# A change to a kernel

A Trainium2 kernel in raw Bass. Each change is traced through the code before it is run; then its result is given, and at the end why.

## The inputs

From the reference program:

~~~python
kernel_name = 'mk_seq_preln_d2_jaxref_r4_3c6320'
~~~

The reference program's inputs, by name, type and shape:

~~~text
L0_attn_x: float32 [16, 512, 256]
L0_attn_Wq: float32 [256, 256]
L0_attn_bq: float32 [256]
L0_attn_Wk: float32 [256, 256]
L0_attn_Wv: float32 [256, 256]
L0_attn_bv: float32 [256]
L0_attn_Wo: float32 [256, 256]
L0_attn_bo: float32 [256]
L0_ffn_w1_w: float32 [1024, 256]
L0_ffn_w1_s: float32 [1024]
L0_ffn_w2_w: float32 [1024, 256]
L0_ffn_w2_s: float32 [1024]
L0_ffn_h1_w: float32 [1024, 1024]
L0_ffn_h1_s: float32 [1024]
L0_ffn_h2_w: float32 [1024, 1024]
L0_ffn_h2_s: float32 [1024]
L0_ffn_w3_w: float32 [256, 1024]
L0_ffn_w3_s: float32 [256]
L1_attn_w_q: float32 [256, 256]
L1_attn_b_q: float32 [256]
L1_attn_w_k: float32 [256, 256]
L1_attn_b_k: float32 [256]
L1_attn_w_v: float32 [256, 256]
L1_attn_b_v: float32 [256]
L1_attn_w_out: float32 [256, 256]
L1_attn_b_out: float32 [256]
L1_ffn_weight: float32 [256, 256]
L1_ffn_aux_weight1: float32 [256, 256]
L1_ffn_aux_weight2: float32 [256, 256]
L1_ffn_bias: float32 [256]
~~~

## The kernel

This version passes the check below. Parts that the changes do not touch are left out, as marked.

~~~python
from collections import namedtuple
from contextlib import ExitStack
import numpy as np
import concourse.bass as bass
from concourse import mybir
F32 = mybir.dt.float32
F32R = mybir.dt.float32r
U16 = mybir.dt.uint16
I32 = mybir.dt.int32
ALU = mybir.AluOpType
ACT = mybir.ActivationFunctionType
AX = mybir.AxisListType
P = 128
D = 256
KD = D // P
HID = 1024
KH = HID // P
S = 512
NB = S // P
T = 16
HEAD = 16
HT = S // 2
HB = HT // P
PAIRS = KH // 2
SLOTS = 4
WHOLES = 2
RING = 4
EPS = 1e-5
LOOK = 2048
SQUARED = 768
SQ = 32
STATS = {"ln_stats": 3, "ln_pow": 1}
ADDS = {
# ... lines 34 to 48 left out
    "DNO": {"xn_ready": NB},
    "T": {"turned": 1, "xt_hi_ready": 2, "xt_lo_ready": 2},
    "AKV": {"att_fill": 1, "k_silu": 1, "phik_ready": 1},
    "AQ": {"att_fill": 2, "phiq_hi": 2, "phiq_ready": 2},
# ... lines 53 to 71 left out
RING_OF = {"": "att_fill", "a": "att_fill", "n": "att_fill", "c": "att_fill", "d": "ffn_fill"}
NOT_SEMAPHORES = {"ffn_fill", "att_fill", "a_tile"}
LATE = "ln_stats ln_pow xn_ready key_bias bias_added turned xt_hi_ready xt_lo_ready v_hi_ready z_hi_ready row_max exp_bias prob_hi_ready inverse tanh_done out_ready".split()
def own_name(name, who):
    return "late_" + name if who == "d" and name in LATE else name
def added(step):
    kind, number, who = step
    adds = ADDS[f"{kind}{number}" if kind in ("FOLD", "TAKE") else kind]
    return {RING_OF[who] if name == "att_fill" else own_name(name, who): n for name, n in adds.items()}
def steps_from(plan):
    steps = []
    for word in plan.split():
        who, _, name = word.rpartition(":")
        kind = name.rstrip("0123456789")
        digits = name[len(kind):]
        steps.append((kind, int(digits) if digits else 0, who))
    return steps
PLAN = steps_from("""
# ... lines 90 to 93 left out
def only(*whose):
    return [s for s in PLAN if s[2] in whose]
CHECKED = ["w12", "h1", "h2", "w3"]
def total(steps):
    out = {}
    for s in steps:
        for name, n in added(s).items():
            out[name] = out.get(name, 0) + n
    return out
LOOKS = [2 * KD * HID // LOOK, KH * HID // LOOK, KH * HID // LOOK, KH * D // LOOK]
Own = namedtuple("Own", "ring own xn turned xt qz kv_b values prob_t cq sm")
class Counts:
    def __init__(self, start, rate=None, it=None):
        self.now, self.rate, self.it = dict(start), rate or {}, it
        self.seen = {}
    def value(self, name, k=0):
        v = self.now.get(name, 0) + k
        r = self.rate.get(name, 0)
        return v if self.it is None or not r else self.it * r + v
    def bank(self, ring, k):
        v = self.now.get(ring, 0) + k
        n, r = v // RING + 1, self.rate.get(ring, 0) // RING
        return v % RING, (n if self.it is None or not r else self.it * r + n)
    def ago(self, ring, kind, j, late=False):
        return self.seen[kind, j, late].get(ring, 0) - self.now.get(ring, 0)
    def ahead(self, step):
        self.seen[step[0], step[1], step[2] == "d"] = dict(self.now)
        for name, n in added(step).items():
            self.now[name] = self.now.get(name, 0) + n
STAGE_OF = {"AST": "A", "BST": "B", "CST": "C", "DST": "C"}
def stage_of(step):
    return "E" if step[2] == "d" else STAGE_OF[step[0]]
def before(value):
    return None if isinstance(value, int) and value <= 1 else value - 1
PROLOGUE = steps_from("""
    a:AST a:ANO a:AB PREP a:T a:AKV0 SCALE a:AKV1 a:AKV2 a:AKV3 a:AS a:AQ a:AM LOOK00 a:AO
    n:BST0 LOOK01 n:BNO0 n:BT0 CHECK0""")
FIRST = steps_from("""
# ... lines 132 to 134 left out
BODY = PLAN
LAST = steps_from("""
    U0 U1 U2 U3 G0 G1 G2 G3 H0 H1 BST1 BNO1 H2 H3 BT1 W0 U0 U1 U2 U3 G0 G1 G2 G3 H0 H1 c:CST c:CNO H2 c:T H3 c:CB W1""")
TAIL = steps_from("""
# ... lines 139 to 141 left out
def build(nc, a):
    with ExitStack() as ctx:
        def sb(name, shape, dt=F32):
            return ctx.enter_context(nc.sbuf_tensor(name, shape, dt))
        def sem(name):
            return ctx.enter_context(nc.semaphore(name))
        banks = {r: [ctx.enter_context(nc.psum_tensor(f"{r}_{b}", [P, 512], F32)) for b in range(RING)]
# ... lines 149 to 156 left out
        def hi_lo(name, shape):
            return [sb(f"{name}_{part}", shape, F32R) for part in ("hi", "lo")]
# ... lines 159 to 185 left out
        xn = sb("xn", [P, NB, D])
        silu_q = xn[:].rearrange("p (k b) d -> p k (b d)", k=KD)
        xt = hi_lo("xt", [P, KD, S])
        qz_hi = sb("qz_hi", [P, KD, S], F32R)
        turned_at = -(-nc.sbuf_base // 32) * 32
        qz = [qz_hi, sb("qz_lo", [P, KD, S], F32R)]
        turned = nc.alloc_sbuf_tensor_at("turned", [P, KD, S], F32, offset=turned_at)
        kv_b = sb("kv_b", [P, NB, D])
        m_parts = sb("m_parts", [P, 2, KD, D], F32R)
# ... lines 195 to 213 left out
        raw_q, raw_k, raw_v, raw_out = (x[:, 2 + n // 2, 2 * (n % 2):2 * (n % 2) + 2, :] for n in range(4))
        raw_f, raw_a1, raw_a2, t1 = (staged[:, n] for n in range(4))
        bk_wide, bv_wide = (raw_a1[:, n].rearrange("p (k n) -> p k n", k=KD) for n in range(KD))
        late_squares = kv_b[:].rearrange("p a d -> p (a d)")
        def late(name, shape, at, dt=F32R):
            return nc.alloc_sbuf_tensor_at(f"late_{name}", shape, dt, offset=late_at + 4 * at)
        late_xn = late("xn", [P, NB, D], 0, F32)
        late_kv_b = late("kv_b", [P, NB, D], NB * D, F32)
        late_xt, late_qz, late_values = ([late(f"{name}_{part}", shape, (2 + 2 * n + k) * NB * D)
                                          for k, part in enumerate(("hi", "lo"))]
                                         for n, (name, shape) in enumerate((("xt", [P, KD, S]), ("qz", [P, KD, S]),
                                                                            ("values", [P, NB, D]))))
        late_turned = late("turned", [P, KD, S], 5 * NB * D, F32)
        late_prob_t = [late(f"prob_t_{part}", [P, NB, P], 8 * NB * D + n * NB * P) for n, part in enumerate(("hi", "lo"))]
        early = Own("att_fill", "", xn, turned, xt, qz, kv_b, values, prob_t, cq, sm)
        own_of = {"a": early, "c": early, "": early, "n": early,
                  "d": Own("ffn_fill", "late_", late_xn, late_turned, late_xt, late_qz, late_kv_b, late_values, late_prob_t, late_cq, late_sm)}
        full = {r: [sem(f"{r}_full{b}") for b in range(RING)] for r in banks}
        taken = {r: [sem(f"{r}_taken{b}") for b in range(RING)] for r in banks}
        names = sorted({n for increments in ADDS.values() for n in increments} - NOT_SEMAPHORES) + ["late_" + n for n in LATE]
        s = {n: sem(n) for n in names}
        x_loaded, x_stored = [sem(f"x_loaded{n}") for n in range(SLOTS)], sem("x_stored")
        a_loaded, c_loaded, small_loaded = sem("a_loaded"), sem("c_loaded"), sem("small_loaded")
        w_bounced = [sem(f"{n}_bounced") for n in CHECKED]
        w_loaded = [[sem(f"{n}_loaded{half}") for half in range(2)] for n in CHECKED]
        consts, wide, all_checked = sem("consts"), sem("wide"), sem("all_checked")
        start = {}
        phases = []
        for steps in (PROLOGUE, FIRST):
            phases.append(dict(start))
            for n, k in total(steps).items():
                start[n] = start.get(n, 0) + k
        phases.append(dict(start))
        rate = total(BODY)
        for n, k in rate.items():
            start[n] = start.get(n, 0) + k * (T - 2)
        phases.append(dict(start))
        for n, k in total(LAST).items():
            start[n] = start.get(n, 0) + k
        phases.append(dict(start))
        def steps_of(part, steps, counts, slots):
            for step in steps:
                part(step, counts, slots)
                counts.ahead(step)
        def walk_first(part):
            beginning = Counts(phases[0])
            steps_of(part, PROLOGUE, beginning, {"a": 0, "n": 0})
            steps_of(part, FIRST, beginning, {"": 0, "a": 1, "n": 1})
        def walk_rest(part):
            straight = Counts(phases[2])
            for it in range(T - 2):
                straight.seen = {}
                steps_of(part, BODY, straight, {"c": it % SLOTS, "": (it + 1) % SLOTS,
                                                "a": (it + 2) % SLOTS, "n": (it + 2) % SLOTS})
            straight.seen = {}
            steps_of(part, LAST, straight, {"c": (T - 2) % SLOTS, "": (T - 1) % SLOTS})
            steps_of(part, TAIL, straight, {"c": (T - 2) % SLOTS, "d": (T - 1) % SLOTS})
        def walk_rest_looped(eng, part):
            with nc.Fori(0, T - 2, engines=[eng.engine], hint_back_edge=True) as it:
                steps_of(part, BODY, Counts(phases[2], rate, it),
                         {"c": eng.snap(it % SLOTS), "": eng.snap((it + 1) % SLOTS),
                          "a": eng.snap((it + 2) % SLOTS), "n": eng.snap((it + 2) % SLOTS)})
            last = Counts(phases[3])
            steps_of(part, LAST, last, {"c": (T - 2) % SLOTS, "": (T - 1) % SLOTS})
            steps_of(part, TAIL, last, {"c": (T - 2) % SLOTS, "d": (T - 1) % SLOTS})
        def walk(part):
            walk_first(part)
            walk_rest(part)
        def wait(eng, which, value):
            if value is not None and not (isinstance(value, int) and value <= 0):
                eng.wait_ge(which, value)
        def wait_apart(eng, which, value):
            if isinstance(value, int):
                eng.wait_ge(which, value)
            else:
                register = eng.to_reg(value)
                eng.wait_ge(consts, 7)
                eng.wait_ge(which, register)
        def to_fill(eng, c, ring, k):
            b, n = c.bank(ring, k)
            wait(eng, taken[ring][b], before(n))
            return banks[ring][b], full[ring][b]
        def filled(eng, c, ring, k):
            b, n = c.bank(ring, k)
            eng.wait_ge(full[ring][b], n)
            return banks[ring][b], taken[ring][b]
        def wait_taken(eng, c, ring, k):
            b, n = c.bank(ring, k)
            eng.wait_ge(taken[ring][b], n)
        two = lambda bank: bank[:].rearrange("p (a n) -> p a n", a=2)
        four = lambda bank: bank[:].rearrange("p (a n) -> p a n", a=4)
        def landed(j):
            return w_loaded[j // 10][j % 10 * 2 // LOOKS[j // 10]]
        def low_halves(j):
            halves = checked[j // 10].bitcast(U16).rearrange("p (n h) -> p n h", h=2)[:, :, 0]
            piece = halves[:, j % 10 * LOOK:(j % 10 + 1) * LOOK]
            return piece[:, :SQUARED], piece[:, SQUARED:]
        row2 = lambda row: row[:, None, :].broadcast_to([P, 2, D])
        block = ctx.enter_context(nc.Block())
        x_in = a["L0_attn_x"].rearrange("t (b p) d -> t p b d", p=P)
        x_out = a["out"].rearrange("t (b p) d -> t p b d", p=P)
        def km(name):
            return a[name].rearrange("(k p) n -> p k n", p=P)
        @block.sync
        def _(sp):
            sp.dma_start(x[:, 0], x_in[0]).then_inc(x_loaded[0], 16)
            sp.dma_start(raw_wkv[:, :, 0:D], km("wk0T")).then_inc(a_loaded, 16)
            sp.dma_start(raw_wkv[:, :, D:2 * D], km("wv0T")).then_inc(a_loaded, 16)
            sp.dma_start(raw_wq, km("wq0T")).then_inc(a_loaded, 16)
            sp.dma_start(wo[:], km("wo0T")).then_inc(a_loaded, 16)
            sp.dma_start(rows[:, 0:5, :], a["rows"][None].broadcast_to([P, 5, D])).then_inc(small_loaded, 16)
            sp.dma_start(cols[:], a["cols"]).then_inc(small_loaded, 16)
            sp.dma_start(scales[:], a["scales"]).then_inc(small_loaded, 16)
            def bounce(layer, *names):
                for name in names:
                    sp.dma_start(a["scratch_" + name], a[name]).then_inc(w_bounced[layer], 16)
            def land(layer, half, name, tile):
                k = tile.shape[1]
                sp.dma_start(tile.bitcast(F32), a["scratch_" + name].rearrange("(k p) n -> p k n", p=P)[:, :k]
                             if half == 0 else
                             a["scratch_" + name].rearrange("(k p) n -> p k n", p=P)[:, -k:])\
                  .then_inc(w_loaded[layer][half], 16)
            bounce(0, "w1T", "w2T")
            sp.dma_start(x[:, 1], x_in[1]).then_inc(x_loaded[1], 16)
            for tile, name in ((raw_f, "wfT"), (raw_a1, "L1_ffn_aux_weight1"), (raw_q, "L1_attn_w_q"),
                               (raw_k, "L1_attn_w_k"), (raw_v, "L1_attn_w_v"), (raw_out, "woutT"),
                               (raw_a2, "L1_ffn_aux_weight2")):
                sp.dma_start(tile, km(name)).then_inc(c_loaded, 16)
            sp.wait_ge(w_bounced[0], 16 * 2)
            land(0, 0, "w1T", w12[:, 0])
            land(0, 1, "w2T", w12[:, 1])
            bounce(1, "h1T")
            bounce(3, "w3T")
            sp.wait_ge(w_bounced[1], 16)
            land(1, 0, "h1T", h1[:, :KH // 2])
            land(1, 1, "h1T", h1[:, KH // 2:])
            bounce(2, "h2T")
            sp.wait_ge(w_bounced[3], 16)
            land(3, 0, "w3T", w3[:])
            sp.wait_ge(w_bounced[2], 16)
            land(2, 0, "h2T", h2[:, :KH // 2])
            land(2, 1, "h2T", h2[:, KH // 2:])
            c = Counts(phases[0])
            for step in PROLOGUE + FIRST:
                if step[:2] == ("FOLD", 1):
                    wait_taken(sp, c, "att_fill", 0)
                    wait_taken(sp, c, "att_fill", 1)
                c.ahead(step)
            for t in range(2, SLOTS):
                sp.dma_start(x[:, t], x_in[t]).then_inc(x_loaded[t], 16)
            for t in range(T - SLOTS):
                sp.wait_ge(s["out_ready"], t + 1)
                sp.dma_start(x_out[t], x[:, t % SLOTS]).then_inc(x_stored, 16)
                sp.wait_ge(x_stored, 16 * t + 16)
                sp.dma_start(x[:, t % SLOTS], x_in[t + SLOTS]).then_inc(x_loaded[t % SLOTS], 16)
            for t in range(T - SLOTS, T):
                if t == T - 1:
                    sp.wait_ge(s["late_out_ready"], 1)
                else:
                    sp.wait_ge(s["out_ready"], t + 1)
                sp.dma_start(x_out[t], x[:, t % SLOTS]).then_inc(x_stored, 16)
            sp.wait_ge(x_stored, 16 * T)
        @block.gpsimd
        def _(pool):
            pool.memset(ident[:], 0.0).then_inc(consts, 1)
            pool.memset(head_mask[:], 1.0).then_inc(consts, 1)
            pool.memset(ones[:], 1.0).then_inc(consts, 1)
            pool.memset(minus_half[:], -0.5).then_inc(consts, 1)
            pool.wait_ge(consts, 4)
            pool.affine_select(out=ident[:], in_=ident[:], compare_op=ALU.not_equal, fill=1.0, base=0,
                               pattern=[[-1, P]], channel_multiplier=1).then_inc(consts, 1)
            hm = head_mask[:].rearrange("p (g r) -> p g r", r=HEAD)
            pool.affine_select(out=hm, in_=hm, compare_op=ALU.is_ge, fill=0.0, base=0,
                               pattern=[[-HEAD, P // HEAD], [0, HEAD]], channel_multiplier=1).then_inc(consts, 1)
            pool.wait_ge(consts, 6)
            pool.affine_select(out=hm, in_=hm, compare_op=ALU.is_ge, fill=0.0, base=HEAD - 1,
                               pattern=[[HEAD, P // HEAD], [0, HEAD]], channel_multiplier=-1).then_inc(consts, 1)
            def add_bias(c, own, xs, bias_row):
                pool.wait_ge(small_loaded, 16 * 3)
                wait_apart(pool, s[own.own + "xn_ready"], c.value(own.own + "xn_ready"))
                for b in range(0, NB, 2):
                    last = pool.tensor_tensor(xs[:, b:b + 2, :], xs[:, b:b + 2, :], row2(bias_row), ALU.add)
                last.then_inc(s[own.own + "bias_added"], 1)
            def inverse_deviation(c, own, stage, nb):
                wait_apart(pool, s[own.own + "ln_stats"], c.value(own.own + "ln_stats", 3))
                pool.tensor_tensor(rstd_of[stage][:, :nb], var_eps_of[stage][:, :nb], minus_half[:, :nb], ALU.pow)\
                    .then_inc(s[own.own + "ln_pow"], 1)
            def part(step, c, slots):
                kind, j, who = step
                own = own_of[who]
                if kind in STAGE_OF:
                    inverse_deviation(c, own, stage_of(step), HB if kind == "BST" else NB)
                elif kind in ("AB", "CB"):
                    add_bias(c, own, x[:, slots[who]], bo_row if kind == "AB" else bout_row)
                elif kind == "U":
                    n = c.now.get("ffn_ready", 0)
                    pool.wait_ge(s["hi_ready"], c.value("hi_ready", 1))
                    blocks = slice(2 * j, 2 * j + 2)
                    pool.tensor_tensor(act_lo[0][:, blocks], whole[:, n % WHOLES], act_hi[0][:, blocks].bitcast(F32),
                                       ALU.subtract).then_inc(s["ffn_ready"], 1)
                elif kind == "CF":
                    for g in range(2):
                        wait_apart(pool, s[own.own + "tanh_done"], c.value(own.own + "tanh_done", g + 1))
                        xs = x[:, slots[who], 2 * g:2 * g + 2, :]
                        last = pool.tensor_tensor(xs, xs, own.kv_b[:, 2 * g:2 * g + 2, :], ALU.add)
                    last.then_inc(s[own.own + "out_ready"], 1)
            walk(part)
        @block.vector
        def _(dve):
            def statistics(c, own, xs, stage, nb):
                mv = mv_of[stage]
                for b in range(nb):
                    last = dve.bn_stats(st[:, b, :], xs[:, b, :])
                last.then_inc(s[own.own + "ln_stats"], 1)
                wait_apart(dve, s[own.own + "ln_stats"], c.value(own.own + "ln_stats", 1))
                for b in range(nb):
                    last = dve.bn_aggr(mv[:, b, :], st[:, b, :])
                last.then_inc(s[own.own + "ln_stats"], 1)
                dve.wait_ge(s[own.own + "ln_stats"], c.value(own.own + "ln_stats", 2))
                dve.tensor_scalar(var_eps_of[stage][:, :nb], mv[:, :nb, 1], EPS, None, ALU.add)\
                   .then_inc(s[own.own + "ln_stats"], 1)
            def normalise(c, own, xs, out, stage, nb):
                dve.wait_ge(s[own.own + "ln_pow"], c.value(own.own + "ln_pow"))
                for b in range(nb):
                    dve.tensor_scalar(out[:, b, :], xs[:, b, :], mv_of[stage][:, b, 0:1],
                                      rstd_of[stage][:, b:b + 1], ALU.subtract, ALU.mult).then_inc(s[own.own + "xn_ready"], 1)
            def part(step, c, slots):
                kind, j, who = step
                own = own_of[who]
                if kind == "AST":
                    n = c.value("a_tile")
                    dve.wait_ge(x_loaded[n % SLOTS], 16 * (n // SLOTS + 1))
                    statistics(c, own, x[:, slots[who]], "A", NB)
                elif kind == "CST":
                    wait_apart(dve, s["b_done"], c.value("b_done"))
                    statistics(c, own, x[:, slots[who]], stage_of(step), NB)
                elif kind in ("ANO", "CNO", "DNO"):
                    normalise(c, own, x[:, slots[who]], own.xn, "A" if kind == "ANO" else "E" if who == "d" else "C", NB)
                elif kind == "CQ":
                    dve.wait_ge(s[own.own + "xn_ready"], c.value(own.own + "xn_ready"))
                    for b in range(NB):
                        last = dve.tensor_tensor_reduce(own.kv_b[:, b, :], own.xn[:, b, :], u_row, 1.0, 0.0,
                                                        ALU.mult, ALU.add, own.cq[:, 0, b:b + 1])
                    last.then_inc(s[own.own + "key_bias"], 1)
                    dve.wait_ge(s[own.own + "key_bias"], c.value(own.own + "key_bias", 1))
                    dve.tensor_scalar(own.cq[:, 1, :], own.cq[:, 0, :], z_bias[:, KD:KD + 1], None, ALU.add)\
                       .then_inc(s[own.own + "key_bias"], 1)
                elif kind == "DST":
                    b, n = c.bank(own.ring, c.ago(own.ring, "CO", NB - 1, who == "d"))
                    wait_apart(dve, taken[own.ring][b], n)
                    statistics(c, own, x[:, slots[who]], stage_of(step), NB)
                elif kind == "BST":
                    xs = x[:, slots[who]]
                    if j == 0:
                        b, n = c.bank("att_fill", c.ago("att_fill", "AO", 0) + 1)
                        wait_apart(dve, taken["att_fill"][b], n)
                    statistics(c, own, xs[:, HB * j:HB * j + HB], "B", HB)
                elif kind == "BNO":
                    normalise(c, own, x[:, slots[who], HB * j:HB * j + HB], xn_b, "B", HB)
                elif kind == "T":
                    norm = "ANO" if who == "a" else "DNO" if ("DNO", 0, who == "d") in c.seen else "CNO"
                    dve.wait_ge(s[own.own + "xn_ready"],
                                c.value(own.own + "xn_ready", c.ago(own.own + "xn_ready", norm, 0, who == "d") + NB))
                    for there in range(0, P, SQ):
                        for here in range(0, P, SQ):
                            into = own.turned[there:there + SQ].rearrange("p k (b n) -> p b k n", b=NB)
                            last = dve.transpose(into[:, :, :, here:here + SQ],
                                                 own.xn[here:here + SQ].rearrange("p b (k n) -> p b k n", k=KD)
                                                 [:, :, :, there:there + SQ])
                    last.then_inc(s[own.own + "turned"], 1)
                    for k in range(KD):
                        dve.wait_ge(s[own.own + "xt_hi_ready"], c.value(own.own + "xt_hi_ready", k + 1))
                        dve.tensor_tensor(own.xt[1][:, k, :], own.turned[:, k, :], own.xt[0][:, k, :].bitcast(F32),
                                          ALU.subtract).then_inc(s[own.own + "xt_lo_ready"], 1)
                elif kind == "BT":
                    bank, out = filled(dve, c, "ffn_fill", 0)
                    dve.wait_ge(s["bt_hi"], c.value("bt_hi", 1))
                    dve.tensor_tensor(half_lo[:], two(bank), half_hi[:].bitcast(F32), ALU.subtract).then_inc(out, 1)
                elif kind == "U":
                    n = c.now.get("ffn_ready", 0)
                    wait_taken(dve, c, "ffn_fill", 0)
                    bank, out = filled(dve, c, "ffn_fill", 1)
                    wait(dve, s["ffn_ready"], c.value("ffn_ready", 1 - WHOLES))
                    for o in range(2):
                        last = dve.scalar_tensor_tensor(whole[:, n % WHOLES, o, :], two(bank)[:, o, :],
                                                        scales[:, 1, 2 * j + o:2 * j + o + 1],
                                                        gated[:, j % 2, o, :], ALU.mult, ALU.mult)
                    last.then_inc(out, 1)
                    wait_taken(dve, c, "ffn_fill", 1)
                    dve.tensor_copy(act_hi[0][:, 2 * j:2 * j + 2], whole[:, n % WHOLES]).then_inc(s["hi_ready"], 1)
                elif kind in ("G", "H"):
                    n, dst, blocks = c.now.get("ffn_ready", 0), 1 if kind == "G" else 0, slice(2 * j, 2 * j + 2)
                    wait_taken(dve, c, "ffn_fill", 0)
                    dve.tensor_copy(act_hi[dst][:, blocks], whole[:, n % WHOLES]).then_inc(s["hi_ready"], 1)
                    dve.wait_ge(s["hi_ready"], c.value("hi_ready", 1))
                    dve.tensor_tensor(act_lo[dst][:, blocks], whole[:, n % WHOLES], act_hi[dst][:, blocks].bitcast(F32),
                                      ALU.subtract).then_inc(s["ffn_ready"], 1)
                elif kind == "W":
                    bank, out = filled(dve, c, "ffn_fill", 0)
                    dve.tensor_tensor(w_tmp[:], two(bank), row2(s3_row), ALU.mult).then_inc(out, 1)
                    wait_taken(dve, c, "ffn_fill", 0)
                    xs = x[:, slots[who], HB * j:HB * j + HB, :]
                    dve.tensor_tensor(xs, xs, w_tmp[:], ALU.add).then_inc(s["b_done"], 1)
                elif kind == "AKV":
                    if j == 0 and c.it is None:
                        dve.wait_ge(small_loaded, 16 * 3)
                    if j == 0:
                        wait(dve, s[own.own + "out_ready"], c.value(own.own + "out_ready"))
                    dve.wait_ge(s["k_silu"], c.value("k_silu", 1))
                    bank, out = filled(dve, c, "att_fill", 0)
                    dve.tensor_tensor(kv_b[:, j, :], bank[:, D:2 * D], bv_row, ALU.add).then_inc(out, 1)
                    dve.tensor_scalar(xn[:, j, :], xn[:, j, :], 1.0, None, ALU.add).then_inc(s["phik_ready"], 1)
                elif kind == "AQ":
                    for k in range(KD):
                        wait_taken(dve, c, "att_fill", k)
                        dve.tensor_scalar(qz[0][:, k, :], silu_q[:, k, :], 1.0, None, ALU.add)\
                           .then_inc(s["phiq_hi"], 1)
                        dve.wait_ge(s["phiq_hi"], c.value("phiq_hi", k + 1))
                        dve.scalar_tensor_tensor(qz[1][:, k, :], silu_q[:, k, :], 1.0, qz[0][:, k, :].bitcast(F32),
                                                 ALU.add, ALU.subtract).then_inc(s["phiq_ready"], 1)
                elif kind == "SCALE":
                    dve.tensor_scalar(scaled_bq[:], cols[:, 0, :], HEAD ** -0.25, None, ALU.mult).then_inc(wide, 1)
                elif kind == "AS":
                    if c.it is None:
                        dve.wait_ge(consts, 7)
                    bank, out = filled(dve, c, "att_fill", 0)
                    dve.tensor_tensor(kv[:], four(bank)[:, 0:2, :], head_mask[:, None, :].broadcast_to([P, 2, P]),
                                      ALU.mult).then_inc(out, 1)
                elif kind == "AM":
                    bank, out = filled(dve, c, "att_fill", 0)
                    dve.wait_ge(s["m_hi_ready"], c.value("m_hi_ready", 1))
                    dve.tensor_tensor(m_sb[1], two(bank), m_sb[0].bitcast(F32), ALU.subtract).then_inc(out, 1)
                elif kind == "CZ":
                    for k in range(KD):
                        bank, out = filled(dve, c, own.ring, k)
                        dve.wait_ge(s[own.own + "z_hi_ready"], c.value(own.own + "z_hi_ready", k + 1))
                        dve.scalar_tensor_tensor(own.qz[1][:, k, :], bank[:], z_bias[:, k:k + 1],
                                                 own.qz[0][:, k, :].bitcast(F32), ALU.add, ALU.subtract).then_inc(out, 1)
                elif kind == "AO":
                    dve.wait_ge(s[own.own + "bias_added"], c.value(own.own + "bias_added"))
                    for g in range(2):
                        bank, out = filled(dve, c, "att_fill", g)
                        xs = x[:, slots[who], 2 * g:2 * g + 2, :]
                        dve.tensor_tensor(xs, two(bank), xs, ALU.add).then_inc(out, 1)
                elif kind == "CV":
                    for g in range(2):
                        bank, out = filled(dve, c, own.ring, g)
                        dve.wait_ge(s[own.own + "v_hi_ready"], c.value(own.own + "v_hi_ready", g + 1))
                        blocks = slice(2 * g, 2 * g + 2)
                        dve.tensor_tensor(own.values[1][:, blocks, :], two(bank), own.values[0][:, blocks, :].bitcast(F32),
                                          ALU.subtract).then_inc(out, 1)
                elif kind == "CP":
                    bank, out = filled(dve, c, own.ring, 0)
                    dve.wait_ge(s[own.own + "prob_hi_ready"], c.value(own.own + "prob_hi_ready", 1))
                    dve.tensor_tensor(own.prob_t[1][:], four(bank), own.prob_t[0][:].bitcast(F32), ALU.subtract)\
                       .then_inc(out, 1)
                elif kind == "CS":
                    bank, _ = filled(dve, c, own.ring, 0)
                    q = slice(j, j + 1)
                    dve.tensor_reduce(own.sm[:, 0, q], bank[:], AX.X, ALU.max).then_inc(s[own.own + "row_max"], 1)
                    dve.wait_ge(s[own.own + "row_max"], c.value(own.own + "row_max", 1))
                    dve.scalar_tensor_tensor(own.sm[:, 1, q], own.sm[:, 0, q], own.cq[:, 1, q], own.cq[:, 1, q],
                                             ALU.add, ALU.subtract).then_inc(s[own.own + "row_max"], 1)
                    dve.wait_ge(s[own.own + "row_max"], c.value(own.own + "row_max", 2))
                    dve.tensor_scalar(own.sm[:, 2, q], own.sm[:, 1, q], -float(D) ** -0.5, None, ALU.mult)\
                       .then_inc(s[own.own + "exp_bias"], 1)
                elif kind == "CO":
                    q = slice(j, j + 1)
                    bank, out = filled(dve, c, own.ring, 0)
                    dve.reciprocal(own.sm[:, 4, q], own.sm[:, 3, q]).then_inc(s[own.own + "inverse"], 1)
                    dve.wait_ge(s[own.own + "inverse"], c.value(own.own + "inverse", 1))
                    dve.wait_ge(s[own.own + "bias_added"], c.value(own.own + "bias_added"))
                    xs = x[:, slots[who], j, :]
                    dve.scalar_tensor_tensor(xs, bank[:, 0:D], own.sm[:, 4, q], xs, ALU.mult, ALU.add).then_inc(out, 1)
                elif kind == "CF":
                    for g in range(2):
                        bank, out = filled(dve, c, own.ring, g)
                        dve.tensor_tensor(own.kv_b[:, 2 * g:2 * g + 2, :], two(bank), row2(fb_row), ALU.add).then_inc(out, 1)
                elif kind == "PREP":
                    for n, (whole_w, parts_w) in enumerate(((raw_wkv, wkv), (raw_wq, wq))):
                        dve.wait_ge(s["split_hi"], n + 1)
                        dve.tensor_tensor(parts_w[1][:], whole_w, parts_w[0][:].bitcast(F32), ALU.subtract)\
                           .then_inc(s["split_lo"], 1)
                elif kind == "WIDE":
                    for k in range(KD):
                        dve.tensor_scalar(bk_wide[:, k, :], ones[:], cols[:, 2, k:k + 1], None, ALU.mult)\
                           .then_inc(wide, 1)
                        dve.tensor_scalar(bv_wide[:, k, :], ones[:], cols[:, 3, k:k + 1], None, ALU.mult)\
                           .then_inc(wide, 1)
                elif kind == "TAKE":
                    first = c.ago("att_fill", "FOLD", j)
                    def take_split(k, dst, nth):
                        bank, out = filled(dve, c, "att_fill", first + k)
                        dve.tensor_copy(dst[0][:], two(bank)).then_inc(s["fold_hi"], 1)
                        dve.wait_ge(s["fold_hi"], nth)
                        dve.tensor_tensor(dst[1][:], two(bank), dst[0][:].bitcast(F32), ALU.subtract).then_inc(out, 1)
                    if j == 0:
                        bank, out = filled(dve, c, "att_fill", first)
                        dve.tensor_copy(t1, two(bank)).then_inc(out, 1)
                        take_split(1, wz, 1)
                        take_split(2, wvo, 2)
                    else:
                        bank, out = filled(dve, c, "att_fill", first)
                        dve.tensor_copy(z_bias[:], bank[:, 0:KD + 1]).then_inc(out, 1)
                        bank, out = filled(dve, c, "att_fill", first + 1)
                        dve.tensor_copy(u_row, two(bank)[:, 1, :])
                        dve.tensor_tensor(bout_row, two(bank)[:, 0, :], bout_row, ALU.add).then_inc(out, 1)
                        take_split(2, wf, 3)
                elif kind == "LOOK":
                    dve.wait_ge(landed(j), 16)
                    dve.tensor_reduce(lowsum[:, j // 10, 2 * (j % 10):2 * (j % 10) + 1], low_halves(j)[1],
                                      AX.X, ALU.max).then_inc(s["look_max"], 1)
                elif kind == "CHECK":
                    bank, out = filled(dve, c, "att_fill", 0)
                    dve.tensor_reduce(flag[:, j:j + 1], bank[:, 0:2 * LOOKS[j]], AX.X, ALU.add).then_inc(out, 1)
                    if j == len(CHECKED) - 1:
                        wait_taken(dve, c, "att_fill", 0)
                        dve.tensor_reduce(flag[:, 4:5], flag[:, 0:4], AX.X, ALU.add).then_inc(all_checked, 1)
            walk(part)
        @block.scalar
        def _(act):
            def part(step, c, slots):
                kind, j, who = step
                own = own_of[who]
                if kind == "T":
                    act.wait_ge(s[own.own + "turned"], c.value(own.own + "turned", 1))
                    for k in range(KD):
                        act.activation(own.xt[0][:, k, :], own.turned[:, k, :], ACT.Copy)\
                           .then_inc(s[own.own + "xt_hi_ready"], 1)
                elif kind == "BT":
                    bank, _ = filled(act, c, "ffn_fill", 0)
                    act.activation(half_hi[:], two(bank), ACT.Copy).then_inc(s["bt_hi"], 1)
                elif kind == "U":
                    if j >= 2:
                        wait_taken(act, c, "ffn_fill", -3)
                    bank, out = filled(act, c, "ffn_fill", 0)
                    for o in range(2):
                        last = act.activation(gated[:, j % 2, o, :], two(bank)[:, o, :], ACT.Silu,
                                              scale=scales[:, 0, 2 * j + o:2 * j + o + 1])
                    last.then_inc(out, 1)
                elif kind in ("G", "H"):
                    n = c.now.get("ffn_ready", 0)
                    act.wait_ge(s["ffn_ready"], c.value("ffn_ready", 1 - WHOLES))
                    bank, out = filled(act, c, "ffn_fill", 0)
                    layer = 2 if kind == "G" else 3
                    for o in range(2):
                        last = act.activation(whole[:, n % WHOLES, o, :], two(bank)[:, o, :], ACT.Gelu,
                                              scale=scales[:, layer, 2 * j + o:2 * j + o + 1])
                    last.then_inc(out, 1)
                elif kind == "AKV":
                    bank, _ = filled(act, c, "att_fill", 0)
                    act.activation(xn[:, j, :], bank[:, 0:D], ACT.Silu, scale=HEAD ** -0.25)\
                       .then_inc(s["k_silu"], 1)
                elif kind == "AQ":
                    act.wait_ge(wide, 1)
                    for k in range(KD):
                        bank, out = filled(act, c, "att_fill", k)
                        act.activation(silu_q[:, k, :], bank[:], ACT.Silu, bias=scaled_bq[:, k:k + 1],
                                       scale=HEAD ** -0.25).then_inc(out, 1)
                elif kind == "CV":
                    for g in range(2):
                        bank, _ = filled(act, c, own.ring, g)
                        act.activation(own.values[0][:, 2 * g:2 * g + 2, :], two(bank), ACT.Copy)\
                           .then_inc(s[own.own + "v_hi_ready"], 1)
                elif kind == "AM":
                    bank, _ = filled(act, c, "att_fill", 0)
                    act.activation(m_sb[0], two(bank), ACT.Copy).then_inc(s["m_hi_ready"], 1)
                elif kind == "CZ":
                    for k in range(KD):
                        bank, _ = filled(act, c, own.ring, k)
                        act.activation(own.qz[0][:, k, :], bank[:], ACT.Identity, bias=z_bias[:, k:k + 1])\
                           .then_inc(s[own.own + "z_hi_ready"], 1)
                elif kind == "CS":
                    bank, out = filled(act, c, own.ring, 0)
# ... lines 688 to 699 left out
                elif kind == "LOOK":
                    act.wait_ge(landed(j), 16)
                    wait(act, s["look_sum"], c.value("look_sum"))
                    act.activation(early_squares[:] if j < 20 else late_squares[:, :SQUARED], low_halves(j)[0], ACT.Square,
                                   accum_out=lowsum[:, j // 10, 2 * (j % 10) + 1:2 * (j % 10) + 2])\
# ... lines 705 to 711 left out
        def _(pe):
            flags = {}
            plain = {"form": None}
            def product(out, pairs):
                for n, (lhsT, rhs) in enumerate(pairs):
                    last = pe.matmul(out, lhsT, rhs, start=n == 0, stop=n == len(pairs) - 1)
                return last
            def pairs3(lhsT, rhs):
                return [(lhsT[0], rhs[0]), (lhsT[0], rhs[1]), (lhsT[1], rhs[0])]
            def product3(out, blocks):
                return product(out, [pair for lhsT, rhs in blocks for pair in pairs3(lhsT, rhs)])
            def of(parts, *index):
                return [part[(slice(None), *index)] for part in parts]
            def ffn_products(c, layer, emit):
                if plain["form"] is not None:
                    emit(plain["form"])
                    return
                if layer not in flags:
                    wait_taken(pe, c, "att_fill", c.ago("att_fill", "CHECK", layer))
                    flags[layer] = pe.value_load(flag[0:1, layer:layer + 1].bitcast(I32))
                with pe.If(flags[layer] != 0):
                    emit(lambda ap: ap.bitcast(F32))
                with pe.Else():
                    emit(lambda ap: ap)
            def hidden(c, layer, weights, src, j):
                bank, done = to_fill(pe, c, "ffn_fill", 0)
                def emit(view):
                    for k in range(KH):
                        if j == 0 and k % 2 == 0:
                            pe.wait_ge(s["ffn_ready"], c.value("ffn_ready", k // 2 + 1 - PAIRS))
                        for o in range(2):
                            w = weights[:, k, (2 * j + o) * P:(2 * j + o + 1) * P]
                            for half, moving in enumerate((act_hi[src], act_lo[src])):
                                last = pe.matmul(two(bank)[:, o, :], view(w), view(moving[:, k, :]),
                                                 start=k == 0 and o == 0 and half == 0,
                                                 stop=k == KH - 1 and half == 1, skip_group_check=True)
                    last.then_inc(done, 1)
                ffn_products(c, layer, emit)
            def part(step, c, slots):
# ... lines 751 to 765 left out
                    def emit(view):
                        for which, (bank, done) in enumerate(((a_bank, a_done), (b_bank, b_done))):
                            for o in range(2):
                                cols_o = slice((2 * j + o) * P, (2 * j + o + 1) * P)
                                last = product(two(bank)[:, o, :],
                                               [(view(w12[:, which, k, cols_o]), view(moving[:, k, :]))
                                                for k in range(KD) for moving in (half_hi, half_lo)])
                            last.then_inc(done, 1)
# ... lines 774 to 780 left out
                    def emit(view):
                        for k in range(KH):
                            if k % 2 == 0:
                                pe.wait_ge(s["ffn_ready"], c.value("ffn_ready", k // 2 + 1 - PAIRS))
                            for b in range(HB):
                                for half, part_of in enumerate((act_hi[0], act_lo[0])):
                                    last = pe.matmul(two(bank)[:, b, :], view(part_of[:, k, b * P:(b + 1) * P]),
                                                     view(w3[:, k, :]), start=k == 0 and b == 0 and half == 0,
                                                     stop=k == KH - 1 and half == 1, skip_group_check=True)
                        last.then_inc(done, 1)
                    ffn_products(c, 3, emit)
                elif kind == "AKV":
                    if j == 0:
                        pe.wait_ge(s["xt_lo_ready"], c.value("xt_lo_ready"))
                        if c.it is None:
                            pe.wait_ge(s["split_lo"], 1)
                    bank, done = to_fill(pe, c, "att_fill", 0)
                    tok = slice(j * P, (j + 1) * P)
                    product3(bank[:], [(of(xt, k, tok), of(wkv, k, slice(None))) for k in range(KD)])\
                        .then_inc(done, 1)
                elif kind == "AQ":
                    if c.it is None:
                        pe.wait_ge(s["split_lo"], 2)
                    for o in range(KD):
                        bank, done = to_fill(pe, c, "att_fill", o)
                        out_o = slice(o * P, (o + 1) * P)
                        product3(bank[:], [(of(wq, k, out_o), of(xt, k, slice(None))) for k in range(KD)])\
                            .then_inc(done, 1)
                elif kind == "AS":
# ... lines 810 to 832 left out
                elif kind == "CV":
                    pe.wait_ge(s[own.own + "xt_lo_ready"], c.value(own.own + "xt_lo_ready"))
                    for g in range(2):
                        bank, done = to_fill(pe, c, own.ring, g)
                        for b in range(2):
                            tok = slice((2 * g + b) * P, (2 * g + b + 1) * P)
                            last = product3(two(bank)[:, b, :],
                                            [(of(own.xt, k, tok), of(wvo, k, slice(None))) for k in range(KD)])
                        last.then_inc(done, 1)
                elif kind == "CZ":
                    for o in range(KD):
                        bank, done = to_fill(pe, c, own.ring, o)
                        out_o = slice(o * P, (o + 1) * P)
                        product3(bank[:], [(of(wz, k, out_o), of(own.xt, k, slice(None))) for k in range(KD)])\
                            .then_inc(done, 1)
                elif kind == "CS":
# ... lines 849 to 852 left out
                    tok = slice(j * P, (j + 1) * P)
                    product3(bank[:], [(of(own.qz, k, tok), of(own.xt, k, slice(None))) for k in range(KD)])\
                        .then_inc(done, 1)
                elif kind == "CP":
# ... lines 857 to 870 left out
                elif kind == "CF":
                    pe.wait_ge(s[own.own + "xt_lo_ready"], c.value(own.own + "xt_lo_ready"))
                    for g in range(2):
                        bank, done = to_fill(pe, c, own.ring, g)
                        for b in range(2):
                            tok = slice((2 * g + b) * P, (2 * g + b + 1) * P)
                            last = product3(two(bank)[:, b, :],
                                            [(of(own.xt, k, tok), of(wf, k, slice(None))) for k in range(KD)])
                        last.then_inc(done, 1)
                elif kind == "FOLD" and j == 0:
# ... lines 881 to 919 left out
def kernel(**inputs):
    import concourse.bacc as bacc
    from concourse.bass_utils import run_bass_kernel_spmd
    def t(name):
        return np.ascontiguousarray(np.asarray(inputs[name]).T)
    def columns(*names):
        return np.ascontiguousarray(np.stack([np.asarray(inputs[name]).reshape(-1, P).T for name in names], axis=1))
# ... lines 927 to 940 left out
    for name, array in given.items():
        arrays["in_" + name] = array
        args[name] = nc.dram_tensor("in_" + name, array.shape, F32, kind="ExternalInput").ap()
    for name in ("w1T", "w2T", "h1T", "h2T", "w3T"):
        args["scratch_" + name] = nc.dram_tensor("scratch_" + name, given[name].shape, F32, kind="Internal").ap()
    args["out"] = nc.dram_tensor("out_0", (T, S, D), F32, kind="ExternalOutput").ap()
# ... lines 947 to 950 left out
~~~

## The check

Each version is built for the chip and then run in the instruction-level simulator with its race detector on. The run must end, and the outputs must be finite and agree with the reference within bounds. A version can fail by a data race, a semaphore race, a deadlock, NaN or inf, wrong values, a read of memory that it has not written, or a refusal by the build. The simulator fills memory that was never written with NaN and refuses most reads of bytes that still belong to an earlier tile.

## Change 1, to the kernel above

~~~diff
--- before.py
+++ after.py
@@ -411,6 +411,11 @@
                     blocks = slice(2 * j, 2 * j + 2)
                     pool.tensor_tensor(act_lo[0][:, blocks], whole[:, n % WHOLES], act_hi[0][:, blocks].bitcast(F32),
                                        ALU.subtract).then_inc(s["ffn_ready"], 1)
+                elif kind == "T":
+                    for k in range(KD):
+                        wait_apart(pool, s[own.own + "xt_hi_ready"], c.value(own.own + "xt_hi_ready", k + 1))
+                        pool.tensor_tensor(own.xt[1][:, k, :], own.turned[:, k, :], own.xt[0][:, k, :].bitcast(F32),
+                                           ALU.subtract).then_inc(s[own.own + "xt_lo_ready"], 1)
                 elif kind == "CF":
                     for g in range(2):
                         wait_apart(pool, s[own.own + "tanh_done"], c.value(own.own + "tanh_done", g + 1))
@@ -448,6 +453,7 @@
                     wait_apart(dve, s["b_done"], c.value("b_done"))
                     statistics(c, own, x[:, slots[who]], stage_of(step), NB)
                 elif kind in ("ANO", "CNO", "DNO"):
+                    wait(dve, s[own.own + "turned"], c.value(own.own + "turned"))
                     normalise(c, own, x[:, slots[who]], own.xn, "A" if kind == "ANO" else "E" if who == "d" else "C", NB)
                 elif kind == "CQ":
                     dve.wait_ge(s[own.own + "xn_ready"], c.value(own.own + "xn_ready"))
@@ -474,6 +480,7 @@
                     norm = "ANO" if who == "a" else "DNO" if ("DNO", 0, who == "d") in c.seen else "CNO"
                     dve.wait_ge(s[own.own + "xn_ready"],
                                 c.value(own.own + "xn_ready", c.ago(own.own + "xn_ready", norm, 0, who == "d") + NB))
+                    wait(dve, s[own.own + "xt_lo_ready"], c.value(own.own + "xt_lo_ready"))
                     for there in range(0, P, SQ):
                         for here in range(0, P, SQ):
                             into = own.turned[there:there + SQ].rearrange("p k (b n) -> p b k n", b=NB)
@@ -481,10 +488,6 @@
                                                  own.xn[here:here + SQ].rearrange("p b (k n) -> p b k n", k=KD)
                                                  [:, :, :, there:there + SQ])
                     last.then_inc(s[own.own + "turned"], 1)
-                    for k in range(KD):
-                        dve.wait_ge(s[own.own + "xt_hi_ready"], c.value(own.own + "xt_hi_ready", k + 1))
-                        dve.tensor_tensor(own.xt[1][:, k, :], own.turned[:, k, :], own.xt[0][:, k, :].bitcast(F32),
-                                          ALU.subtract).then_inc(s[own.own + "xt_lo_ready"], 1)
                 elif kind == "BT":
                     bank, out = filled(dve, c, "ffn_fill", 0)
                     dve.wait_ge(s["bt_hi"], c.value("bt_hi", 1))
~~~

### Trace

1. The diff, hunk by hunk.
- Pool `part` gains kind `"T"`: per k it waits `xt_hi_ready`, reads `own.turned` and `own.xt[0]`, writes `own.xt[1]`, increments `xt_lo_ready`.
- DVE `ANO/CNO/DNO` gains a wait on `turned` before `xn` is written.
- DVE `T` gains a wait on `xt_lo_ready` before the transposes into `turned`.
- DVE `T` loses its two `xt_hi_ready` waits and two subtractions.

2. Is the count right? `"T": {"turned": 1, "xt_hi_ready": 2, "xt_lo_ready": 2}`. Pool now makes the two increments and DVE makes none. In the prologue `a:T` Pool waits for 1, then 2, on `xt_hi_ready`, and raises `xt_lo_ready` to 1, then 2. At `a:AKV0` PE waits `c.value("xt_lo_ready")` = 2. If trip i has m earlier T steps, Pool waits 2m+1 and 2m+2, and PE waits 2m+2. One engine owns the semaphore, so no foreign increment can meet a wait.

3. Are the new DVE waits off by one? At prologue `ANO`, `turned` is 0 and `wait` skips it. At the prologue T `xt_lo_ready` is 0, also skipped. At the second early-owned T the values are turned 1 and lo 2, exactly the previous T's. For `d`, `late_turned` and `late_xt_lo_ready` start at 0 and skip. Both names are in `LATE`, so Pool's late T has its semaphores. No wait asks for its own step.

4. Can this cycle? `walk(part)` is used by Pool and DVE; every engine goes through the steps in plan order. Within T: DVE `turned`, then ACT `act.wait_ge(turned, +1)`, then Pool, then PE at a later step. The new DVE waits name earlier steps only. Pool's other waits are met in the same step (`hi_ready` +1 in U, `ln_stats` +3, `tanh_done`) by engines that do not wait for a later Pool step, or by an earlier step or a load (`xn_ready` and `small_loaded` in `add_bias`). Acyclic.

5. `turned` is not private: `turned_at` is taken just before `sb("qz_lo")`, so it covers the bytes of `qz[1]`. Can DVE overwrite it while Pool still reads? In `AQ` DVE writes `qz[1]` after `wait_taken(att_fill, k)`. That needs ACT's Silu, which needs PE's AQ product, issued after PE's AKV0 wait on `xt_lo_ready`. Pool has finished by then. In `CZ` DVE waits for PE's CZ bank. PE's CZ itself reads `xt[1]`; its own lines have no wait, while `CV` waits `xt_lo_ready`. The order of CV and CZ lies in the plan lines left out. The PE read already needed a preceding wait on this same semaphore, and that wait now also covers Pool's read. `late_turned` at 5*NB*D is the same pairing with the low part of `late_qz`.

6. Next T: may the transposes overwrite `turned` while ACT or Pool reads it? DVE waits for all earlier `xt_lo_ready`; Pool reached those after `xt_hi_ready`, so both readers are finished. ACT rewrites `xt[0]` only after the new `turned`, hence after Pool's read of the old `xt[0]`.

7. Does Pool write `xt[1]` before PE has finished reading the old one? DVE used to write it with what it knew at the transposes plus ACT's progress. Pool gets both through `turned` and `xt_hi_ready`. DVE had consumed the earlier AQ, CS and CF banks by `filled` or by ACT's `taken`, so the edge carries over. Pool's read of the DVE-written `turned` follows the same path.

8. What went with the removed waits? DVE's `xt_hi_ready` wait also proved its own transposes complete. The following `xn` writers: `ANO/CNO/DNO` now wait `turned`; ACT's AKV and AQ Silus follow ACT's `turned` wait; DVE's AKV add follows `k_silu`. Another possible loss is `CQ` writing `kv_b` after an old Tanh. `CNO` waits `ln_pow`, which Pool raises after its previous CF, and that CF waited `tanh_done` and read `kv_b`. This covers LAST too.

9. Operand legality: `turned`, `xt[0]` and `xt[1]` are all SBUF, shape [128, 512], with fp32 views in and an F32R tile out, the form Pool's `U` already subtracts in. The Trainium skill's GPSIMD reference keeps core k on its own 16 partitions; the producers here are DVE and ACT, both behind a semaphore. No PSUM operand. The second k waits before it is issued, and it touches a disjoint slice. `wait_apart` gets plain integers, because `walk` is unrolled, so no register is needed.

10. Values: the same subtraction and rounding type, merely on another engine. The skill says Pool's ordinary elementwise path computes in fp32.

11. Weighing: the riskiest access is Pool's read of `turned` beneath the later `qz_lo` write. PE's `xt_lo_ready` wait in AKV0 closes it for the attention branch, and CV's closes it for the other if CV precedes CZ. The forecast is a pass, with remaining doubt in the omitted plan and aliasing lines.

Verdict before the run: it passes the check (chance of passing: 88 in 100).

### Result

The version passed the check.

## Why change 1 passed

A near version failed with a data race:

~~~text
RaceCondition: Single-core race (core 0)
WRITE(xn) without proper synchronization with prior op READ(xn) which is DVE instruction #334, but this WRITE is only synchronized with DVE instructions through #332.
Prior Instruction I-1562 : DVE StreamTranspose wait:S[xt_lo_ready]>=6 out=[dt.float32@turned_50_set:[[1024, 32], [128, 4], [512, 2], [1, 32]]] in=[dt.float32@xn_set:[[1024, 32], [128, 8], [1, 32]]] 
[cut]
~~~

From that version to this one:

~~~diff
--- before.py
+++ after.py
@@ -454,4 +454,5 @@
                     statistics(c, own, x[:, slots[who]], stage_of(step), NB)
                 elif kind in ("ANO", "CNO", "DNO"):
+                    wait(dve, s[own.own + "turned"], c.value(own.own + "turned"))
                     normalise(c, own, x[:, slots[who]], own.xn, "A" if kind == "ANO" else "E" if who == "d" else "C", NB)
                 elif kind == "CQ":
~~~

The weakest place is write-after-read on `xn`, on one engine. `T` transposes read `own.xn`, and a later `ANO` or `CNO` writes it through `normalise`. In the passing kernel DVE then waited on `xt_hi_ready`. ACT raises that only after `act.wait_ge(s[own.own + "turned"], ...)`, so the wait also proved the transposes complete. The change moves that wait to Pool with the subtraction.

The added `wait(dve, s[own.own + "turned"], c.value(own.own + "turned"))` restores the proof: `turned` rises on the last transpose, and the count covers every earlier `T`.

The near version lacks only this line. Its message names DVE #334, a StreamTranspose reading `xn`, against a write synchronised only through #332. The transpose carries `xt_lo_ready>=6`, the guard added in `T`; at two increments per `T`, it belongs to the fourth early `T`. The writer is not named; it is likely the next `normalise`. After an `a:T`, `k_silu` passes the order back to DVE through ACT. After a `c:T` that path is missing; `CV`'s `v_hi_ready` wait would also pass the order back, so the fault needs the next `xn` write to come before it, and the plan lines that would show this are left out.

The deciding rule is inferred from the message and the repair, since the writer is not named: for the race detector, queue order on DVE alone does not order a write after an earlier read. The Trainium skill's VectorE page reports stale results only for same-engine read-after-write, and states no such measurement for this order. A chip run of the near version: not run.

The trace in hindsight. The forecast was right. Step 8 decided it: it asked what the removed `xt_hi_ready` waits had proved and closed the `xn` writers with the `turned` wait, which is exactly where the near version fails. Step 5 left the order of `CV` and `CZ` to plan lines left out, and assumed that an earlier wait protects the PE read; step 8's `kv_b` argument also leans on unprinted `BODY` order. The pass settles both doubts for the simulator. Step 11 ranked the `qz_lo` overlay as riskiest, while the near run shows the `xn` rewrite as the exposed place once its line is missing.

To carry over. When work moves from one engine to another together with its waits, list what each removed wait also proved about the old engine's own earlier instructions, and check the next writer of every buffer those instructions read.
